# A change to a kernel

A Trainium2 kernel in raw Bass. Each change is traced through the code before it is run; then its result is given, and at the end why.

## The inputs

From the reference program:

~~~python
kernel_name = 'mk_gnn_ffn_d2_gnn_r8_ec4ae7'
~~~

The reference program's inputs, by name, type and shape:

~~~text
x: float32 [3125, 512]
src: int32 [53125]
dst: int32 [53125]
L0_gnn_Wk: float32 [512, 512]
L0_gnn_bk: float32 [512]
L0_gnn_Wq: float32 [512, 512]
L0_gnn_bq: float32 [512]
L0_gnn_Wv: float32 [512, 512]
L0_gnn_bv: float32 [512]
L0_gnn_Wff: float32 [512, 512]
L0_gnn_bff: float32 [512]
L0_ffn_Wa: float32 [3, 160, 160]
L0_ffn_ba: float32 [3, 160]
L0_ffn_Ws: float32 [3, 160, 160]
L0_ffn_bs: float32 [3, 160]
L1_gnn_W1: float32 [512, 512]
L1_gnn_b1: float32 [512]
L1_gnn_W2: float32 [512, 512]
L1_gnn_b2: float32 [512]
L1_gnn_W3: float32 [512, 512]
L1_gnn_b3: float32 [512]
L1_ffn_w_gate: float32 [1408, 512]
L1_ffn_w_up: float32 [1408, 512]
L1_ffn_w_down: float32 [512, 1408]
~~~

## The kernel

This version passes the check below. Parts that the changes do not touch are left out, as marked.

~~~python
from contextlib import ExitStack, contextmanager
import numpy as np
import concourse.bass as bass
from concourse import mybir
F32 = mybir.dt.float32
I32 = mybir.dt.int32
U32 = mybir.dt.uint32
F32R = mybir.dt.float32r
ALU = mybir.AluOpType
ACT = mybir.ActivationFunctionType
AX = mybir.AxisListType
P = 128
N, D = 3125, 512
T = 125
NT = N // T
KT = D // P
H, DH = 8, 64
E = 53125
EC = E // T
STEP = 256
U = 8
# ... lines 22 to 27 stand in the diff
GE = 160
FF = 1408
FT = FF // P
EPS = 1e-5
RNE = 12582912.0
def rows(i):
    return bass.ds(i * T, T)
def over(eng, count, *stages, peel=0):
    most = max(lag for lag, _ in stages)
    first = most + most % 2
    last = first + (count - peel - first) // 2 * 2
# ... lines 39 to 42 left out
    for n in range(first):
        items(n, n % 2)
    with eng.Fori(first, last - 1, 2) as n:
# ... lines 46 to 52 left out
def phase(nc, dmas=(), reached=0):
    with ExitStack() as stack:
        used = []
        def sem(name):
            used.append(stack.enter_context(nc.semaphore(name)))
            return used[-1]
        yield sem
        with nc.Block() as block:
            @block.sync
            def _(sp):
                for s in used:
                    sp.sem_clear(s)
            if dmas:
                @block.gpsimd
                def _(pool):
                    for s in dmas:
                        pool.wait_ge(s, reached)
                    pool.dma_reset()
                    for s in dmas:
                        pool.sem_clear(s)
class Chain:
    def __init__(self, eng, sem, per=0):
        self.eng, self.sem, self.per, self.base, self.n = eng, sem, per, 0, 0
    def start(self, i):
        self.base, self.n = i * self.per, 0
    def link(self, ins):
        self.n += 1
        ins.then_inc(self.sem, 1)
        self.eng.wait_ge(self.sem, self.base + self.n)
# ... lines 82 to 88 stand in the diff
    g_d = [dram("g0_d", [N, D]), dram("g1_d", [N, D])]
    wT_d = [dram("wgT_d", [P, KT, FF]), dram("wuT_d", [P, KT, FF]), dram("wdT_d", [P, FT, D])]
    with ExitStack() as whole:
        def sb_in(stack):
            return lambda name, shape, dt=F32: stack.enter_context(nc.sbuf_tensor(name, shape, dt))
        sb = sb_in(whole)
        landed = [whole.enter_context(nc.semaphore(f"landed{r}")) for r in range(RING)]
        ident = sb("ident", [P, P])
        eps = sb("eps", [P, 1])
        graph = ExitStack()
        gb = sb_in(graph)
        iota_t = gb("iota_t", [P, T])
        slot_src = gb("slot_src", [P, SC + AHEAD], U32)
# ... lines 102 to 106 left out
        nibble_w = nibble_weights(gb)
        deal = ExitStack()
        addr = sb_in(deal)("addr", [P, EC], U32)
        pair = sb_in(deal)("pair", [P, EC, 2], I32)
# ... lines 111 to 136 stand in the diff
            gcn_dense(nc, sb_in, n, ident, W, b, acc, dis, x2, g_d[(n + 1) % 2])
        gcn.close()
        graph.close()
        swiglu(nc, sb_in, ident, eps, wT_d, g_d[1], out)
def place_edges(nc, sb_in, c, x, src, dst, slots_d, nibble_w, Wa, ba, Ws, bs):
    ident, iota_t, slot_dst, step_tile, e9 = c["ident"], c["iota_t"], c["slot_dst"], c["step_tile"], c["e9"]
    x_sb, addr, pay = c["x_sb"], c["addr"], c["pair"]
    with phase(nc) as sem, ExitStack() as ph:
        sb = sb_in(ph)
# ... lines 146 to 162 left out
        end = sb("end", [P, NT])
# ... lines 164 to 173 left out
        blank_out, chain, cnt_ready, counted = sem("blank_out"), sem("deal_chain"), sem("cnt_ready"), sem("counted")
        tri0, id0, x_loaded = sem("tri0"), sem("id0"), sem("x_loaded")
        block = ph.enter_context(nc.Block())
        @block.sync
        def _(sp):
            sp.dma_start(edges[0:T, 0, :], src.rearrange("(p c) -> p c", p=T)).then_inc(edges_in, 16)
            sp.dma_start(edges[0:T, 1, :], dst.rearrange("(p c) -> p c", p=T)).then_inc(edges_in, 16)
            for t in range(0, NT, 5):
                sp.dma_start(x_sb[0:T, t * D:(t + 5) * D].rearrange("p (t d) -> p t d", d=D),
                             x[t * T:(t + 5) * T, :].rearrange("(t p) d -> p t d", p=T)).then_inc(x_loaded, 16)
            load_nibble_weights(nc, sp, nibble_w, nibble_in, Wa, ba, Ws, bs)
            sp.wait_ge(blank_ready, 2)
            sp.dma_start(slots_d.rearrange("(p c) two -> p c two", p=P), blank[:]).then_inc(blank_out, 16)
            sp.wait_ge(blank_out, 16)
            sp.wait_ge(x_loaded, 16 * (NT // 5))
        @block.gpsimd
        def _(pool):
            nc.gpsimd.iota(iota_i[:], [[1, T]], base=0, channel_multiplier=0).then_inc(pool_consts, 1)
            nc.gpsimd.iota(slot0_i[:], [[STEP, NS]], base=0, channel_multiplier=0).then_inc(pool_consts, 1)
            nc.gpsimd.memset(tri[:], 1.0).then_inc(tri0, 1)
            nc.gpsimd.memset(ident[:], 0.0).then_inc(id0, 1)
            pool.wait_ge(tri0, 1)
            nc.gpsimd.affine_select(out=tri[:], in_=tri[:], compare_op=ALU.is_gt, fill=0.0, base=0,
                                    pattern=[[1, P]], channel_multiplier=-1).then_inc(pool_consts, 1)
            pool.wait_ge(id0, 1)
            nc.gpsimd.affine_select(out=ident[:], in_=ident[:], compare_op=ALU.not_equal, fill=1.0, base=0,
                                    pattern=[[1, P]], channel_multiplier=-1).then_inc(pool_consts, 1)
        @block.tensor
        def _(pe):
            pe.wait_ge(pool_consts, 4)
            pe.wait_ge(nibble_in, nibble_loads)
            for q in range(2):
                for n, o, m in GE_PARTS:
                    for n2, o2, m2 in GE_PARTS:
                        t = nc.tensor.transpose(pw[0:m, q, n, o2:o2 + m2], nibble_w["w2n"][0:m2, q, n2, o:o + m],
                                                ident[0:m2, 0:m2])
            t.then_inc(w2_turned, 1)
            pe.wait_ge(cnt_ready, 2)
            nc.tensor.matmul(pcount[0:T, 0, 0:NT], tri[0:T, 0:T], cnt[0:T, :], start=True, stop=True)
            nc.tensor.matmul(pcount[0:T, 1, 0:NT], ones[0:T, 0:T], cnt[0:T, :],
                             start=True, stop=True).then_inc(counted, 1)
# ... lines 215 to 217 left out
            def link(ins):
                done[0] += 1
                ins.then_inc(chain, 1)
                dve.wait_ge(chain, done[0])
# ... lines 222 to 252 left out
                    nc.vector.tensor_copy(nibble_w["w2"][0:m, q, n, :], pw[0:m, q, n, 0:GE])
# ... lines 254 to 285 left out
def project(nc, sb_in, ident, eps, xq, Wq, bq, Wk, bk, Wv, bv, k_d, v_d,
            addr, pair, slots_d, slot_src, slot_dst, w_gate, w_up, w_down, wT_d,
            scattered):
    with phase(nc, [scattered], 16 * EC) as sem, ExitStack() as ph:
        sb = sb_in(ph)
# ... lines 291 to 296 left out
        back = sb("back", [P, SC, 2], I32)
# ... lines 298 to 308 left out
        b_in, chain, carrier = sem("bqkv_in"), sem("p1_chain"), sem("p1_carrier")
        staged, turn, baclanded = sem("staged"), sem("deal_turn"), sem("baclanded")
        whi_ready, wlo_ready, var_ready, std_ready, y_ready, yT_psum, hi_ready, lo_ready, m_ready, added = (
# ... lines 312 to 315 left out
        block = ph.enter_context(nc.Block())
# ... lines 317 to 392 left out
        def _(act):
            def root(i, s):
                act.wait_ge(var_ready, i + 1)
                nc.scalar.activation(std[0:T, s, :], mv[0:T, s, 1:2], ACT.Sqrt,
                                     bias=eps[0:T, :]).then_inc(std_ready, 1)
            def turn(i, s):
                act.wait_ge(yT_psum, i + 3)
                act.wait_ge(m_ready, 3 * i + 3)
                nc.scalar.copy(yT_hi[:, s, :], psT[:, s, 0:KT * T]).then_inc(hi_ready, 1)
            for n in range(3):
                act.wait_ge(w_in[n], 16)
                nc.scalar.copy(w_hi[:, n], w[:, n]).then_inc(whi_ready, 1)
            over(act, NT, (0, root), (1, turn))
            ternary.place(act)
        @block.tensor
        def _(pe):
            pe.sem_inc(yT_psum, 2)
            pe.sem_inc(m_ready, 6)
            def transposes(i, s):
# ... lines 412 to 416 left out
                t.then_inc(yT_psum, 1)
# ... lines 418 to 439 left out
def stage_index(nc, act, slot_src, index, i, u, consumed, index_ready):
    act.wait_ge(consumed, i + u + RING)
    nc.scalar.copy(index[:, u // RING % 2, :], slot_src[:, bass.ds((i + u) * 2, 2 * RING)]).then_inc(index_ready, 1)
def gather_steps(nc, pool, rows_d, index, index_ready, buf, consumed, turn, landed):
    with pool.Fori(0, NS - U + 1, U) as i:
        for u in range(U):
            if u % RING == 0:
                pool.wait_ge(index_ready, i // RING + u // RING + 1)
# ... lines 448 to 450 left out
            for h in range(2):
                col = 2 * (u % RING) + h
# ... lines 453 to 456 left out
def score_pass(nc, sb_in, ident, iota_t, slot_src, slot_dst, step_tile, e9, q_sb, k_d, landed):
    with phase(nc, landed, 32 * NS // RING) as sem, ExitStack() as ph:
        sb = sb_in(ph)
        index = sb("landeddex", [P, 2, 2 * RING], U32)
# ... lines 461 to 464 left out
        prod = sb("prod", [P, RING, 2 * D])
        psT = ph.enter_context(nc.psum_tensor("psT2", [P, 2, 512], F32))
        psQ = ph.enter_context(nc.psum_tensor("psQ2", [P, 2, 1024], F32))
        index_ready, turn, off_ready, oh_ready, ohT_psum, ohT_ready, q_ready, scored, reduced = (
            sem("p2_" + n) for n in ("index_ready", "turn", "off_ready", "oh_ready", "ohT_psum", "ohT_ready",
                                     "q_ready", "scored", "reduced"))
        block = ph.enter_context(nc.Block())
        @block.gpsimd
        def _(pool):
            gather_steps(nc, pool, k_d, index, index_ready, krows, scored, turn, landed)
        @block.scalar
        def _(act):
            act.sem_inc(ohT_ready, 2)
            def turn_onehots(s, b):
                act.wait_ge(ohT_psum, s + 3)
                act.wait_ge(q_ready, s + 1)
                nc.scalar.copy(ohT[0:T, b, :], psT[0:T, b, 0:2 * P]).then_inc(ohT_ready, 1)
            stage_index(nc, act, slot_src, index, 0, 0, scored, index_ready)
            for b in range(2):
                distances(nc, off, iota_t, slot_dst, b, b).then_inc(off_ready, 1)
                act.wait_ge(off_ready, b + 1)
                onehots(nc, oh, off, b).then_inc(oh_ready, 1)
# ... lines 487 to 494 stand in the diff
                    onehots(nc, oh, off, u % 2).then_inc(oh_ready, 1)
        @block.tensor
        def _(pe):
            pe.sem_inc(ohT_psum, 2)
            pe.sem_inc(q_ready, 2)
            def transposes(s, b):
                pe.wait_ge(oh_ready, s + 1)
                pe.wait_ge(ohT_ready, s + 1)
                for h in range(2):
                    t = nc.tensor.transpose(psT[0:T, b, h * P:(h + 1) * P], oh[:, b, h, :], ident[:])
                t.then_inc(ohT_psum, 1)
            transposes(0, 0)
            with pe.Fori(0, NS - U + 1, U) as i:
                for u in range(U):
                    s, b = i + u, u % 2
                    transposes(s + 1, (u + 1) % 2)
                    tile = pe.value_load(step_tile[0:1, bass.ds(s, 1)], min_val=0, max_val=NT - 1)
                    pe.wait_ge(ohT_ready, s + 3)
                    pe.wait_ge(scored, s + RING + 3)
                    for h in range(2):
                        t = nc.tensor.matmul(psQ[:, b, h * D:(h + 1) * D], ohT[0:T, b, h * P:(h + 1) * P],
                                             q_sb[0:T, bass.ds(tile * D, D)], start=True, stop=True)
                    t.then_inc(q_ready, 1)
        @block.vector
        def _(dve):
            dve.sem_inc(scored, 2 * RING)
            dve.sem_inc(reduced, RING)
            def multiply(i, u):
# ... lines 523 to 526 left out
                nc.vector.tensor_tensor(prod[:, r, :], psQ[:, u % 2, :], krows[:, r, :], ALU.mult).then_inc(scored, 1)
            def reduce(i, u):
                s = i + u
                dve.wait_ge(scored, s + 2 * RING + 1)
                nc.vector.tensor_reduce(chunk_pair(e9, s, H + 1)[:, :, 0:H],
                                        prod[:, u % RING, :].rearrange("p (c h d) -> p c h d", c=2, h=H),
                                        AX.X, ALU.add).then_inc(reduced, 1)
# ... lines 534 to 539 left out
def softmax_weights(nc, sb_in, slot_dst, e9, acc):
    with phase(nc) as sem, ExitStack() as ph:
        sb = sb_in(ph)
# ... lines 543 to 546 left out
        chain, most_ready, top_ready, shift_ready = sem("p3_chain"), sem("most"), sem("top"), sem("shift")
        scores = e9[:].rearrange("p (c w) -> p c w", w=H + 1)[:, :, 0:H]
        block = ph.enter_context(nc.Block())
        @block.vector
        def _(dve):
            c = Chain(dve, chain)
            c.link(nc.vector.tensor_scalar(empty[:], slot_dst[:, 0:SC], 0.0, -1e30, ALU.is_lt, ALU.mult))
            c.link(nc.vector.tensor_tensor(
                scores, scores, empty[:].rearrange("p (c w) -> p c w", w=1).to_broadcast([P, SC, H]), ALU.add))
            nc.vector.tensor_reduce(most[:], scores, AX.XY, ALU.max).then_inc(most_ready, 1)
            dve.wait_ge(top_ready, 1)
            nc.vector.tensor_scalar(shift[:], top[:], -(DH ** -0.5), 3.0, ALU.mult, ALU.add).then_inc(shift_ready, 1)
        @block.gpsimd
        def _(pool):
            nc.gpsimd.memset(acc[:], 0.0)
            pool.wait_ge(most_ready, 1)
            nc.gpsimd.partition_all_reduce(top[:], most[:], P, bass.bass_isa.ReduceOp.max).then_inc(top_ready, 1)
        @block.scalar
        def _(act):
            act.wait_ge(shift_ready, 1)
            nc.scalar.activation(scores, scores, ACT.Exp, bias=shift[:], scale=DH ** -0.5)
def aggregate(nc, sb_in, name, iota_t, slot_src, slot_dst, step_tile, rows_d, acc, e9, landed):
    width = AW if e9 is not None else D
    with phase(nc, landed, 32 * NS // RING) as sem, ExitStack() as ph:
        sb = sb_in(ph)
        index = sb(name + "_index", [P, 2, 2 * RING], U32)
# ... lines 573 to 577 left out
        index_ready, turn, off_ready, oh_ready, msg_ready, summed, added = (
            sem(f"{name}_{n}") for n in ("index_ready", "turn", "off_ready", "oh_ready", "msg_ready", "summed",
                                         "added"))
        used = summed if e9 is None else msg_ready
        block = ph.enter_context(nc.Block())
        @block.gpsimd
        def _(pool):
            gather_steps(nc, pool, rows_d, index, index_ready, got, used, turn, landed)
        @block.scalar
        def _(act):
            stage_index(nc, act, slot_src, index, 0, 0, used, index_ready)
            act.sem_inc(oh_ready, 1)
# ... lines 590 to 597 stand in the diff
                    act.wait_ge(summed, i + u + 2 * RING - 1)
                    onehots(nc, oh, off, u % 2).then_inc(oh_ready, 1)
        def arrived(eng, i, u):
            eng.wait_ge(landed[u % RING], i * (32 // RING) + 32 * (u // RING + 1))
        def weigh(dve, i, u):
            if e9 is not None:
# ... lines 604 to 606 left out
                nc.vector.tensor_tensor(
                    msg[:, u % RING, :].rearrange("p (c h d) -> p c h d", c=2, h=H),
                    got[:, u % RING, :].rearrange("p (c h d) -> p c h d", c=2, h=H),
                    chunk_pair(e9, s, H + 1)[:, :, 0:H].rearrange("p c (h o) -> p c h o", o=1).to_broadcast(
# ... lines 611 to 633 left out
        def _(dve):
            dve.sem_inc(added, 2)
            def add(i, u):
# ... lines 637 to 641 left out
                nc.vector.tensor_tensor(part, part, ps[0:T, b, 0:width], ALU.add).then_inc(added, 1)
# ... lines 643 to 654 left out
def after_attention(nc, sb_in, ident, eps, x, Wff, bff, nibble_w, acc, dis, x2, g_d):
    feat_stack = ExitStack()
    sb = sb_in(feat_stack)
# ... lines 658 to 661 left out
    res = sb("res", [P, NT, 2, 2, 2])
# ... lines 663 to 665 left out
def attention_out(nc, sb_in, ident, eps, x, Wff, bff, acc, dis, x2, nib, marks, opc):
    with phase(nc) as sem, ExitStack() as ph:
        sb = sb_in(ph)
# ... lines 669 to 689 left out
        w_in, whi_ready, wlo_ready, w16_ready, chain, chain1, chain3, carrier, deg_sqrt = (
# ... lines 691 to 693 left out
        att_ready, attT_psum, hi_ready, lo_ready, m_ready, xb_ready, x1_ready, var_ready, std_ready, x2_ready = (
# ... lines 695 to 698 left out
        block = ph.enter_context(nc.Block())
        @block.sync
        def _(sp):
            sp.dma_start(w[:], Wff.rearrange("(k p) n -> p k n", p=P)).then_inc(w_in, 16)
            sp.dma_start(b[:], bff.rearrange("(o n) -> o n", o=1).to_broadcast([P, D])).then_inc(w_in, 16)
            def load(i, s):
                sp.wait_ge(x1_ready, i + 1)
                sp.dma_start(xt[0:T, s, :], x[rows(i), :]).then_inc(x_in[s], 16)
            over(sp, NT, (0, load))
        @block.gpsimd
        def _(pool):
            nc.gpsimd.iota(w16_i[:], [[0, 4], [-1, 16]], base=16, channel_multiplier=0).then_inc(w16_ready, 1)
            pool.sem_inc(x2_ready, 2)
            pool.wait_ge(w_in, 32)
            def add_bias(i, s):
                pool.wait_ge(x_in[s], lap(i, s))
                pool.sem_inc(pool_carrier, 1)
                nc.gpsimd.tensor_tensor(xt[0:T, s, :], xt[0:T, s, :], b[0:T, :], ALU.add).then_inc(xb_ready, 1)
            def second_residual(i, s):
                pool.wait_ge(chain3, 3 * i + 2)
                pool.sem_inc(pool_carrier, 1)
                nc.gpsimd.tensor_tensor(x2[0:T, bass.ds(i * D, D)], x1[0:T, s, :], y[0:T, s, :],
                                        ALU.add).then_inc(x2_ready, 1)
            over(pool, NT, (0, add_bias), (1, second_residual))
        @block.scalar
        def _(act):
            act.wait_ge(w_in, 32)
            nc.scalar.copy(w_hi[:], w[:]).then_inc(whi_ready, 1)
            act.wait_ge(deg_sqrt, 1)
            nc.scalar.activation(dis[0:T, :], dis[0:T, :], ACT.Sqrt).then_inc(deg_sqrt, 1)
            def high(i, s):
                act.wait_ge(attT_psum, i + 3)
                act.wait_ge(m_ready, i + 1)
                nc.scalar.copy(attT_hi[:, s, :], psT[:, s, 0:KT * T]).then_inc(hi_ready, 1)
            def root(i, s):
                act.wait_ge(var_ready, i + 1)
                nc.scalar.activation(std[0:T, s, :], mv[0:T, s, 1:2], ACT.Sqrt, bias=eps[0:T, :]).then_inc(std_ready, 1)
            over(act, NT, (0, high), (2, root))
# ... lines 737 to 759 left out
        def _(dve):
# ... lines 761 to 786 left out
            def residual(i, s):
# ... lines 788 to 791 left out
                nc.vector.tensor_tensor(x1[0:T, s, :], psM[0:T, s, :], xt[0:T, s, :], ALU.add).then_inc(x1_ready, 1)
                dve.wait_ge(x1_ready, i + 3)
                c1.link(nc.vector.bn_stats(stats[0:T, s, :], x1[0:T, s, :]))
                dve.sem_inc(carrier, 1)
                nc.vector.bn_aggr(mv[0:T, s, :], stats[0:T, s, :]).then_inc(var_ready, 1)
                c1.end()
            def features(i, s):
                c3.start(i)
                dve.wait_ge(std_ready, i + 1)
# ... lines 801 to 814 left out
GE_PARTS = ((0, 0, P), (1, P, GE - P))
def nibble_weights(sb):
    return dict(w1=sb("w1", [P, 2, GE]), w2n=sb("w2n", [P, 2, 2, GE]),
                w2=sb("w2", [P, 2, 2, GE]),
                w3=sb("w3", [P, 2, 2, 2]),
                b2=sb("b2", [P, 2, 2]),
                b3=sb("b3", [P, 2, 2]))
def load_nibble_weights(nc, sp, weights, w_in, Wa, ba, Ws, bs):
    w1, w2n, w3, b2, b3 = (weights[k] for k in ("w1", "w2n", "w3", "b2", "b3"))
    with nc.allow_non_contiguous_dma(reason="a few columns of small weights"):
        for q, (W, bias) in enumerate(((Wa, ba), (Ws, bs))):
            for r, f in ((0, 0), (1, 1), (2, 35), (3, 36)):
                sp.dma_start(w1[r:r + 1, q, :], W[0, :, f:f + 1].rearrange("o d -> d o")).then_inc(w_in, 16)
            sp.dma_start(w1[4:5, q, :], bias[0:1, :]).then_inc(w_in, 16)
            for n, o, m in GE_PARTS:
                sp.dma_start(w2n[0:m, q, n, :], W[1, o:o + m, :]).then_inc(w_in, 16)
                sp.dma_start(w3[0:m, q, n, :], W[2, 100:102, o:o + m].rearrange("o d -> d o")).then_inc(w_in, 16)
                sp.dma_start(b2[0:m, q, n:n + 1], bias[1:2, o:o + m].rearrange("o d -> d o")).then_inc(w_in, 16)
            sp.dma_start(b3[:, q, :], bias[2:3, 100:102].to_broadcast([P, 2])).then_inc(w_in, 16)
    return 2 * (5 + 6 + 1)
def nibble_pipelines(nc, sb_in, ident, weights, nib, opc, res):
    G = 2
    C = G * 2 * T
    NG = -(-NT // G)
    def tiles_of(g):
        return NT - (NG - 1) * G if isinstance(g, int) and g == NG - 1 else G
    with phase(nc) as sem, ExitStack() as ph:
        sb = sb_in(ph)
        set_ = sb("nib_set", [P, NT, 4])
        val = sb("nib_val", [P, NT, 4])
        feat = sb("feat", [P, NT + 1, 2, 5])
        w1, w2, w3, b2, b3 = (weights[k] for k in ("w1", "w2", "w3", "b2", "b3"))
        fst = sb("fst", [P, 2, G * 2, 5])
# ... lines 848 to 864 stand in the diff
            c.link(nc.vector.tensor_tensor(val[0:T], val[0:T], set_[0:T], ALU.mult))
            for a in range(2):
                c.link(nc.vector.tensor_copy(feat[0:T, 0:NT, :, a], val[0:T, :, 2 * a:2 * a + 2]))
            for p in range(2):
                c.link(nc.vector.tensor_copy(feat[0:T, 0:NT, p, 2:4], opc[0:T]))
            def stage(g, s):
                dve.wait_ge(f_psum, g + 1)
                k = tiles_of(g)
# ... lines 873 to 890 stand in the diff
                act.wait_ge(f_psum, g + 3)
                act.wait_ge(l1, 2 * g + 2)
                cols = tiles_of(g) * 2 * T
                nc.scalar.copy(fT[0:5, s, 0:cols], psF[0:5, 0:cols]).then_inc(f_ready, 1)
            def layer1(q):
                def rectify(g, s):
                    act.wait_ge(l1, 2 * g + q + 5)
                    cols = tiles_of(g) * 2 * T
                    for n, o, m in GE_PARTS:
                        t = nc.scalar.activation(h1[0:m, s, q, n, 0:cols], ps1[0:m, q, n, 0:cols], ACT.Relu)
                    t.then_inc(r1, 1)
                return rectify
            def layer2(q):
                def rectify(g, s):
                    act.wait_ge(l2, 2 * g + q + 1)
                    cols = tiles_of(g) * 2 * T
                    for n, o, m in GE_PARTS:
                        t = nc.scalar.activation(h2[0:m, s, q, n, 0:cols], ps2[0:m, n, 0:cols], ACT.Relu,
# ... lines 909 to 915 stand in the diff
            pe.sem_inc(l1, 4)
            pe.sem_inc(f_ready, 1)
            pe.sem_inc(r1, 2)
            pe.sem_inc(r2, 1)
            pe.sem_inc(r3, 1)
            def features(g, s):
                pe.wait_ge(staged, g + 1)
                pe.wait_ge(f_ready, g + 1)
                for j in range(tiles_of(g) * 2):
                    t = nc.tensor.transpose(psF[0:5, j * T:(j + 1) * T], fst[0:T, s, j, :], ident[0:T, 0:T])
                t.then_inc(f_psum, 1)
            def layer1(q):
                def products(g, s):
                    pe.wait_ge(f_ready, g + 2)
# ... lines 930 to 936 stand in the diff
            def layer2(q):
                def products(g, s):
                    cols = tiles_of(g) * 2 * T
                    pe.wait_ge(r1, 2 * g + q + 3)
# ... lines 941 to 965 stand in the diff
        madd = sb("madd", [P, NT])
        msub = sb("msub", [P, NT])
        not_add = sb("not_add", [P, NT])
# ... lines 969 to 974 left out
        carry = sb("carry", [P, NT])
        stats = sb("stats6", [P, 2, 6])
        mv = sb("mv6", [P, 2, 2])
# ... lines 978 to 985 stand in the diff
            nc.gpsimd.iota(iota16_i[:], [[1, 16]], base=0, channel_multiplier=0).then_inc(i_ready, 1)
        @block.sync
        def _(sp):
            def store(i, s):
                sp.wait_ge(g_ready, i + 1)
                sp.dma_start(g_d[rows(i), :], acc[0:T, bass.ds(i * AW, D)]).then_inc(g_out, 16)
            over(sp, NT, (0, store))
            sp.wait_ge(g_out, 16 * NT)
        @block.scalar
        def _(act):
            def root(i, s):
                act.wait_ge(var_ready, i + 1)
                nc.scalar.activation(std[0:T, s, :], mv[0:T, s, 1:2], ACT.Sqrt, bias=eps[0:T, :]).then_inc(std_ready, 1)
            over(act, NT, (0, root))
        @block.vector
        def _(dve):
            c = Chain(dve, chain)
            v = nc.vector
            m0, m1, m2 = (marks[0:T, :, j] for j in range(3))
            c.link(v.tensor_tensor(madd[0:T], m0, m1, ALU.mult))
            c.link(v.tensor_scalar(not_add[0:T], m1, -1.0, 1.0, ALU.mult, ALU.add))
            c.link(v.tensor_tensor(msub[0:T], m0, m2, ALU.mult))
            c.link(v.tensor_tensor(msub[0:T], msub[0:T], not_add[0:T], ALU.mult))
            for m, q, to in ((madd, 0, pick), (msub, 1, tmp)):
                c.link(v.tensor_tensor(to[0:T], res[0:T, :, q].rearrange("p t a b -> p t (a b)"),
                                       m[0:T].rearrange("p (t o) -> p t o", o=1).to_broadcast([T, NT, 4]), ALU.mult))
            c.link(v.tensor_tensor(pick[0:T], pick[0:T], tmp[0:T], ALU.add))
            c.link(v.tensor_tensor(twice[0:T], madd[0:T], msub[0:T], ALU.add))
# ... lines 1014 to 1033 left out
            def statistics(i, s):
                c2.start(i)
                c2.link(v.bn_stats(stats[0:T, s, :], x2[0:T, bass.ds(i * D, D)]))
                dve.sem_inc(carrier, 1)
                v.bn_aggr(mv[0:T, s, :], stats[0:T, s, :]).then_inc(var_ready, 1)
                c2.end()
            def normalize(i, s):
                c3.start(i)
                dve.wait_ge(std_ready, i + 1)
                c3.link(v.reciprocal(rstd[0:T, s, :], std[0:T, s, :]))
                c3.link(v.tensor_tensor(rstd[0:T, s, :], rstd[0:T, s, :], dis[0:T, bass.ds(i, 1)], ALU.mult))
                v.tensor_scalar(acc[0:T, bass.ds(i * AW, D)], x2[0:T, bass.ds(i * D, D)], mv[0:T, s, 0:1],
                                rstd[0:T, s, 0:1], ALU.subtract, ALU.mult).then_inc(g_ready, 1)
# ... lines 1047 to 1052 left out
def gcn_dense(nc, sb_in, n, ident, W, b, acc, dis, x2, g_d):
    last = n == 2
    with phase(nc) as sem, ExitStack() as ph:
        sb = sb_in(ph)
# ... lines 1057 to 1066 left out
        w_in, whi_ready, wlo_ready, z_ready, zT_psum, hi_ready, lo_ready, m_ready, h_ready, g_ready = (
            sem(f"g{n}_{k}") for k in ("w_in", "whi_ready", "wlo_ready", "z_ready", "zT_psum", "hi_ready", "lo_ready",
                                       "m_ready", "h_ready", "g_ready"))
        g_out, carrier = [sem(f"g{n}_out0"), sem(f"g{n}_out1")], sem(f"g{n}_carrier")
        block = ph.enter_context(nc.Block())
        @block.sync
        def _(sp):
            sp.dma_start(w[:], W.rearrange("(k p) n -> p k n", p=P)).then_inc(w_in, 16)
            sp.dma_start(bias[:], b.rearrange("(o n) -> o n", o=1).to_broadcast([P, D])).then_inc(w_in, 16)
            def store(i, s):
                if last:
                    sp.wait_ge(g_ready, i + 1)
                    sp.dma_start(g_d[rows(i), :], h[0:T, s, :]).then_inc(g_out[s], 16)
                else:
                    sp.wait_ge(g_ready, i + 3)
                    sp.dma_start(g_d[rows(i), :], acc[0:T, bass.ds(i * AW, D)]).then_inc(g_out[s], 16)
            over(sp, NT, (0, store))
            granted = 16 if last else 0
            sp.wait_ge(g_out[0], 16 * (NT // 2 + 1) + granted)
            sp.wait_ge(g_out[1], 16 * (NT // 2) + granted)
        @block.gpsimd
        def _(pool):
            def take(i, s):
                pool.wait_ge(zT_psum, i + 1)
                pool.sem_inc(carrier, 1)
                nc.gpsimd.tensor_copy(z[0:T, s, :], acc[0:T, bass.ds(i * AW, D)]).then_inc(z_ready, 1)
            over(pool, NT, (0, take))
# ... lines 1094 to 1157 left out
class Ternary:
    PG = 4
    def __init__(self, nc, sem, sb, ph, ident, w_gate, w_up, w_down, wT_d):
        self.nc, self.ident = nc, ident
# ... lines 1162 to 1170 left out
        self.chain, self.quantized, self.turned, self.placed, self.carrier, self.blank = (
            sem("t_" + k) for k in ("chain", "quantized", "turned", "placed", "carrier", "blank"))
        self.w_in, self.w_out = [sem("t_in0"), sem("t_in1")], [sem("t_out0"), sem("t_out1")]
    def each(self, eng, *stages):
        first = 0
# ... lines 1176 to 1225 left out
    def transpose(self, pe):
        def piece(n, s, run, m):
            pe.wait_ge(self.quantized, n + 1)
            pe.wait_ge(self.placed, n + 1)
            for g in range(run[3]):
                t = self.nc.tensor.transpose(self.ps[:, s, g * P:(g + 1) * P], self.w[:, s, g * P:(g + 1) * P],
                                             self.ident[:])
            t.then_inc(self.turned, 1)
        self.each(pe, (0, piece))
    def place(self, act):
# ... lines 1236 to 1238 left out
        def piece(n, s, run, m):
# ... lines 1240 to 1242 left out
            self.nc.scalar.copy(self.wT[:, s, 0:wide], self.ps[:, s, 0:wide]).then_inc(self.placed, 1)
        self.each(act, (0, piece))
def swiglu(nc, sb_in, ident, eps, wT_d, x3_d, out):
    G = 3
    C = G * T + G * T % 2
    NG = NT // G
    RAW, QF = 4, FF // 2
    EARLY_F = 4
    with phase(nc) as sem, ExitStack() as ph:
        sb = sb_in(ph)
# ... lines 1253 to 1259 left out
        yT = [sb("yT_hi", [P, KT, C], F32R), sb("yT_lo", [P, KT, C], F32R)]
        sg = sb("sg", [P, 2, C])
        hid = sb("hid", [P, 2, C])
        hT = [sb("hT_hi", [P, FT, C], F32R), sb("hT_lo", [P, FT, C], F32R)]
        raw = sb("w_raw", [P, RAW, QF])
        psT = ph.enter_context(nc.psum_tensor("psT8", [P, 512], F32))
        psG = ph.enter_context(nc.psum_tensor("psG", [P, 2, 512], F32))
        psU = ph.enter_context(nc.psum_tensor("psU", [P, 2, 512], F32))
# ... lines 1268 to 1277 stand in the diff
            return t[:].rearrange("p a b -> p (a b)")[:, q * QF:(q + 1) * QF]
        block = ph.enter_context(nc.Block())
        def over_groups(eng, group):
            cols = T + T % 2
            group(0, G, C, G)
            with eng.Fori(1, NG - 1) as g:
                group(g, G, C, G)
            group(NG - 1, G, C, NT - NG * G)
            group(NG, NT - NG * G, cols, 0)
        @block.sync
        def _(sp):
            def load_weights(some):
                for n in some:
                    w, q = pieces[n]
                    if n >= RAW:
                        sp.wait_ge(wlo, n - RAW + 1)
                    sp.dma_start(raw[:, n % RAW, :], part(wT_d[w], q)).then_inc(w_in[n % RAW], 16)
            def load(g, tiles):
                for j in range(tiles):
                    sp.wait_ge(yT_psum, g * G + j + 1)
                    sp.dma_start(xt[0:T, j, :], x3_d[rows(g * G + j), :]).then_inc(x_in[j], 16)
            def group(g, tiles, cols, following):
# ... lines 1300 to 1305 left out
                for j in range(tiles):
                    sp.wait_ge(o_ready, g * G + j + G + 1)
# ... lines 1308 to 1313 left out
            for j in range(G):
                sp.wait_ge(o_out[j], 16 * (NG + (2 if j < NT - NG * G else 1)))
        @block.vector
        def _(dve):
            c1, c2 = Chain(dve, chain1, 1), Chain(dve, chain2, 2)
            def split_weights(n):
                w, q = pieces[n]
                dve.wait_ge(whi, n + 1)
                nc.vector.tensor_tensor(part(wT[w][1], q), raw[:, n % RAW, :], part(wT[w][0], q).bitcast(F32),
                                        ALU.subtract).then_inc(wlo, 1)
            def statistics(g, tiles):
                for j in range(tiles):
# ... lines 1326 to 1328 left out
                    dve.sem_inc(carrier, 1)
                    nc.vector.bn_aggr(mv[0:T, j, :], stats[0:T, j, :]).then_inc(var_ready, 1)
                    c1.end()
            def normalize(g, tiles):
                for j in range(tiles):
                    c2.start(g * G + j)
                    dve.wait_ge(std_ready, g * G + j + 1)
# ... lines 1336 to 1339 left out
            def low_y(g, j):
                dve.wait_ge(yhi, g * G + j + 1)
                nc.vector.tensor_tensor(
                    yT[1][:, :, j * T:(j + 1) * T], psT[:, 0:KT * T].rearrange("p (k t) -> p k t", k=KT),
                    yT[0][:, :, j * T:(j + 1) * T].bitcast(F32), ALU.subtract).then_inc(ylo, 1)
            def group(g, tiles, cols, following):
                def low(f):
                    n, s = g * FT + f, f % 2
                    dve.wait_ge(hhi, n + 1)
                    nc.vector.tensor_tensor(hT[1][:, f, 0:cols], hid[:, s, 0:cols],
                                            hT[0][:, f, 0:cols].bitcast(F32), ALU.subtract).then_inc(hlo, 1)
                for f in range(FT):
                    n, s = g * FT + f, f % 2
                    dve.wait_ge(sig, n + 1)
# ... lines 1354 to 1387 left out
        def _(act):
# ... lines 1389 to 1397 left out
            def high_y(g, tiles):
                for j in range(tiles):
                    act.wait_ge(yT_psum, g * G + j + G + 1)
                    nc.scalar.copy(yT[0][:, :, j * T:(j + 1) * T],
                                   psT[:, 0:KT * T].rearrange("p (k t) -> p k t", k=KT)).then_inc(yhi, 1)
            def group(g, tiles, cols, following):
                def high(f):
                    act.wait_ge(prod, g * FT + f + 3)
                    nc.scalar.copy(hT[0][:, f, 0:cols], hid[:, f % 2, 0:cols]).then_inc(hhi, 1)
                for f in range(FT):
                    n, s = g * FT + f, f % 2
                    act.wait_ge(gu, n + 1)
                    act.wait_ge(prod, n + 1)
                    nc.scalar.activation(sg[:, s, 0:cols], psG[:, s, 0:cols], ACT.Silu).then_inc(sig, 1)
# ... lines 1412 to 1420 left out
            act.wait_ge(cleared, 2)
# ... lines 1422 to 1426 left out
        def _(pe):
            pe.sem_inc(yT_psum, G)
            def transposes(g, j):
                i = g * G + j
                pe.wait_ge(chain2, 2 * i + 2)
                if not isinstance(i, int) or i:
                    pe.wait_ge(ylo, i)
# ... lines 1434 to 1436 left out
                t.then_inc(yT_psum, 1)
            def group(g, tiles, cols, following):
                pe.wait_ge(ylo, g * G + tiles)
                for f in range(FT):
                    n, s = g * FT + f, f % 2
                    pe.wait_ge(prod, n + 1)
# ... lines 1443 to 1446 left out
                    t.then_inc(gu, 1)
                if isinstance(g, int) and g == 0:
                    pe.wait_ge(wlo, len(pieces))
                for j in range(G):
                    if j < following:
                        transposes(g + 1, j)
                    if j == 0:
                        pe.wait_ge(hlo, g * FT + FT + 2)
                    if j < tiles:
                        pe.wait_ge(o_ready, g * G + j + 1)
# ... lines 1457 to 1459 left out
                        t.then_inc(d_ready, 1)
            for j in range(G):
                transposes(0, j)
            pe.wait_ge(wlo, early)
# ... lines 1464 to 1467 left out
def kernel(**inputs):
# ... lines 1469 to 1472 left out
    for name in _INS:
        a = np.ascontiguousarray(inputs[name])
        arrays[f"in_{name}"] = a
        args.append(nc.dram_tensor(f"in_{name}", a.shape, mybir.dt.from_np(a.dtype), kind="ExternalInput").ap())
    out = nc.dram_tensor("out", (N, D), F32, kind="ExternalOutput").ap()
    build(nc, *args, out)
    r = run_bass_kernel_spmd(nc, [arrays], core_ids=[0])
    return r.results[0]["out"]
~~~

## The check

Each version is built for the chip and then run in the instruction-level simulator with its race detector on. The run must end, and the outputs must be finite and agree with the reference within bounds. A version can fail by a data race, a semaphore race, a deadlock, NaN or inf, wrong values, a read of memory that it has not written, or a refusal by the build. The simulator fills memory that was never written with NaN and refuses most reads of bytes that still belong to an earlier tile. The race detector takes semaphore waits and drains, with what follows from them, as order. Queue order serves between TensorE's matmuls and transposes, except in the row-tile case below; on another engine it does not order a compute instruction's write after an earlier compute instruction's read, whatever the distance. It also counts as data races, when nothing orders them, two engines on one PSUM bank and 32-partition quadrant, reads included; two matmuls from different row tiles of one tiling mode into one bank and quadrant; and two Pool instructions in which different Q7 cores both read or both write the same 16 partitions, the cores being counted from each operand's start partition. A wait on an engine's compute instruction covers its earlier compute instructions. Most reads of SBUF or PSUM bytes last written under another tensor's name are refused, padding included.

## Change 1, to the kernel above

~~~diff
--- before.py
+++ after.py
@@ -22,6 +22,7 @@
 RING = 4
 NS = -(-((E + NT * (STEP - 1)) // STEP) // U) * U
 SC = NS * STEP // P
+STAGE = 2
 AHEAD = 2 * RING
 SCAT = 25
 AW = D + H + 1
@@ -82,7 +83,7 @@
     def end(self):
         assert self.n == self.per, (self.n, self.per)
 def build(nc, x, src, dst, Wk, bk, Wq, bq, Wv, bv, Wff, bff, Wa, ba, Ws, bs,
-          W1, b1, W2, b2, W3, b3, w_gate, w_up, w_down, out, stop_after=99):
+          W1, b1, W2, b2, W3, b3, w_gate, w_up, w_down, out):
     dram = lambda name, shape, dt=F32: nc.dram_tensor(name, shape, dt, kind="Internal").ap()
     slots_d = dram("slots_d", [P * SC, 2], I32)
     k_d, v_d = dram("k_d", [N, D]), dram("v_d", [N, D])
@@ -111,26 +112,16 @@
         place_edges(nc, sb_in, dict(ident=ident, eps=eps, iota_t=iota_t, slot_src=slot_src, slot_dst=slot_dst,
                                     step_tile=step_tile, e9=e9, x_sb=acc, addr=addr, pair=pair), x, src, dst, slots_d,
                     nibble_w, Wa, ba, Ws, bs)
-        if stop_after == 0:
-            return
         project(nc, sb_in, ident, eps, acc, Wq, bq, Wk, bk, Wv, bv, k_d, v_d,
                 addr, pair, slots_d, slot_src, slot_dst, w_gate, w_up, w_down, wT_d,
                 landed[0])
         deal.close()
-        if stop_after == 1:
-            return
         score_pass(nc, sb_in, ident, iota_t, slot_src, slot_dst, step_tile, e9, acc, k_d, landed)
-        if stop_after == 2:
-            return
         softmax_weights(nc, sb_in, slot_dst, e9, acc)
         aggregate(nc, sb_in, "att", iota_t, slot_src, slot_dst, step_tile, v_d, acc, e9, landed)
-        if stop_after == 3:
-            return
         gcn = ExitStack()
         x2 = sb_in(gcn)("x2", [P, NT * D])
         after_attention(nc, sb_in, ident, eps, x, Wff, bff, nibble_w, acc, dis, x2, g_d[0])
-        if stop_after == 4:
-            return
         for n, (W, b) in enumerate(((W1, b1), (W2, b2), (W3, b3))):
             aggregate(nc, sb_in, f"gcn{n}", iota_t, slot_src, slot_dst, step_tile, g_d[n % 2], acc, None,
                       landed)
@@ -487,8 +478,8 @@
             turn_onehots(0, 0)
             with act.Fori(0, NS - U + 1, U) as i:
                 for u in range(U):
-                    if u % RING == 0:
-                        stage_index(nc, act, slot_src, index, i, u + RING, scored, index_ready)
+                    if u % RING == STAGE:
+                        stage_index(nc, act, slot_src, index, i, u - STAGE + RING, scored, index_ready)
                     distances(nc, off, iota_t, slot_dst, i + u + 2, u % 2).then_inc(off_ready, 1)
                     turn_onehots(i + u + 1, (u + 1) % 2)
                     act.wait_ge(off_ready, i + u + 3)
@@ -590,8 +581,8 @@
             distances(nc, off, iota_t, slot_dst, 0, 0).then_inc(off_ready, 1)
             with act.Fori(0, NS - U + 1, U) as i:
                 for u in range(U):
-                    if u % RING == 0:
-                        stage_index(nc, act, slot_src, index, i, u + RING, used, index_ready)
+                    if u % RING == STAGE:
+                        stage_index(nc, act, slot_src, index, i, u - STAGE + RING, used, index_ready)
                     act.wait_ge(oh_ready, i + u + 1)
                     distances(nc, off, iota_t, slot_dst, i + u + 1, (u + 1) % 2).then_inc(off_ready, 1)
                     act.wait_ge(off_ready, i + u + 1)
@@ -848,17 +839,36 @@
         fT = sb("fT", [P, 2, C])
         h1 = sb("h1", [P, 2, 2, 2, C])
         h2 = sb("h2", [P, 2, 2, 2, C])
+        w1p = sb("w1p", [P, 2, GE])
+        w3p = sb("w3p", [P, 2, 2, 4])
+        r3T = sb("r3T", [4, NT * 2 * T])
         psF = ph.enter_context(nc.psum_tensor("psF", [P, 512], F32))
         ps1 = ph.enter_context(nc.psum_tensor("ps1", [P, 2, 2, 512], F32))
         ps2 = ph.enter_context(nc.psum_tensor("ps2", [P, 2, 512], F32))
         ps3 = ph.enter_context(nc.psum_tensor("ps3", [P, 512], F32))
         chain = sem("p5_chain")
-        staged, f_psum, f_ready, l1, r1, l2, r2, l3, r3 = (
-            sem("p5_" + n) for n in ("staged", "f_psum", "f_ready", "l1", "r1", "l2", "r2", "l3", "r3"))
+        padded, staged, f_psum, f_ready, w3_ready, l1, r1, l2, r2, l3, r3, r_psum = (
+            sem("p5_" + n) for n in ("padded", "staged", "f_psum", "f_ready", "w3_ready", "l1", "r1", "l2", "r2", "l3",
+                                     "r3", "r_psum"))
         block = ph.enter_context(nc.Block())
+        @block.gpsimd
+        def _(pool):
+            nc.gpsimd.memset(w1p[:], 0.0).then_inc(padded, 1)
+            nc.gpsimd.memset(fT[:], 0.0).then_inc(padded, 1)
+            pool.wait_ge(padded, 1)
+            nc.gpsimd.tensor_copy(w1p[0:5], w1[0:5]).then_inc(padded, 1)
+            nc.gpsimd.memset(h1[:, :, :, 1, :], 0.0).then_inc(padded, 1)
+            nc.gpsimd.memset(h2[:, :, :, 1, :], 0.0).then_inc(padded, 1)
         @block.vector
         def _(dve):
             c = Chain(dve, chain)
+            for first, end in ((GE - P, 64), (64, P)):
+                nc.vector.memset(w2[first:end, :, 1, :], 0.0)
+            c.link(nc.vector.memset(w3p[:], 0.0))
+            for q in range(2):
+                for n, o, m in GE_PARTS:
+                    t = nc.vector.tensor_copy(w3p[0:m, q, n, 2 * q:2 * q + 2], w3[0:m, q, n, :])
+            t.then_inc(w3_ready, 1)
             c.link(nc.vector.memset(feat[:], 1.0))
             c.link(nc.vector.tensor_scalar(set_[0:T], nib[0:T], 0.0, None, ALU.is_gt))
             c.link(nc.vector.tensor_scalar(val[0:T], nib[0:T], -1.0, 16.0, ALU.mult, ALU.add))
@@ -873,18 +883,14 @@
                 nc.vector.tensor_copy(fst[0:T, s, 0:k * 2, :].rearrange("p (t q) f -> p t (q f)", q=2),
                                       feat[0:T, bass.ds(g * G, k), :, :].rearrange("p t q f -> p t (q f)")
                                       ).then_inc(staged, 1)
-            def results(g, s):
-                dve.wait_ge(l3, g + 1)
-                k = tiles_of(g)
-                for q in range(2):
-                    for p in range(2):
-                        o = (q * 2 + p) * G * 2
-                        t = nc.vector.tensor_tensor(
-                            res[0:T, bass.ds(g * G, k), q, p, :],
-                            ps3[0:T, o:o + k * 2].rearrange("p (t r) -> p t r", t=k),
-                            b3[0:T, q, :].rearrange("p (o r) -> p o r", o=1).to_broadcast([T, k, 2]), ALU.add)
-                t.then_inc(r3, 1)
-            over(dve, NG, (0, stage), (4, results), peel=1)
+            over(dve, NG, (0, stage), peel=1)
+            dve.wait_ge(r_psum, 1)
+            back = psF[0:T, 0:NT * 8].rearrange("p (t a q r) -> p t a q r", a=2, q=2, r=2)
+            for q in range(2):
+                for a in range(2):
+                    nc.vector.tensor_tensor(res[0:T, :, q, a, :], back[:, :, a, q, :],
+                                            b3[0:T, q, :].rearrange("p (o r) -> p o r", o=1).to_broadcast([T, NT, 2]),
+                                            ALU.add)
         @block.scalar
         def _(act):
             def features(g, s):
@@ -909,7 +915,13 @@
                                                  bias=b2[0:m, q, n:n + 1])
                     t.then_inc(r2, 1)
                 return rectify
-            over(act, NG, (0, features), (1, layer1(0)), (2, layer2(0)), (1, layer1(1)), (2, layer2(1)), peel=1)
+            def results(g, s):
+                act.wait_ge(l3, g + 1)
+                cols = tiles_of(g) * 2 * T
+                nc.scalar.copy(r3T[:, bass.ds(g * C, cols)], ps3[0:4, 0:cols]).then_inc(r3, 1)
+            act.wait_ge(padded, 5)
+            over(act, NG, (0, features), (4, results), (1, layer1(0)), (2, layer2(0)), (1, layer1(1)),
+                 (2, layer2(1)), peel=1)
         @block.tensor
         def _(pe):
             pe.sem_inc(f_psum, 2)
@@ -930,7 +942,7 @@
                     pe.wait_ge(r1, 2 * g + q + 1)
                     cols = tiles_of(g) * 2 * T
                     for n, o, m in GE_PARTS:
-                        t = nc.tensor.matmul(ps1[0:m, q, n, 0:cols], w1[0:5, q, o:o + m], fT[0:5, s, 0:cols],
+                        t = nc.tensor.matmul(ps1[0:m, q, n, 0:cols], w1p[:, q, o:o + m], fT[:, s, 0:cols],
                                              start=True, stop=True)
                     t.then_inc(l1, 1)
                 return products
@@ -941,25 +953,27 @@
                     pe.wait_ge(r2, 2 * g + q + 1)
                     for n, o, m in GE_PARTS:
                         for n1, o1, m1 in GE_PARTS:
-                            t = nc.tensor.matmul(ps2[0:m, n, 0:cols], w2[0:m1, q, n1, o:o + m],
-                                                 h1[0:m1, s, q, n1, 0:cols], start=(n1 == 0), stop=(n1 == 1))
+                            t = nc.tensor.matmul(ps2[0:m, n, 0:cols], w2[:, q, n1, o:o + m],
+                                                 h1[:, s, q, n1, 0:cols], start=(n1 == 0), stop=(n1 == 1))
                     t.then_inc(l2, 1)
                 return products
             def layer3(g, s):
-                k = tiles_of(g)
+                cols = tiles_of(g) * 2 * T
                 pe.wait_ge(r2, 2 * g + 3)
                 pe.wait_ge(r3, g + 1)
                 for q in range(2):
-                    for p in range(2):
-                        for j in range(k):
-                            col = ((q * 2 + p) * G + j) * 2
-                            for n, o, m in GE_PARTS:
-                                t = nc.tensor.matmul(ps3[0:T, col:col + 2],
-                                                     h2[0:m, s, q, n, (j * 2 + p) * T:(j * 2 + p + 1) * T],
-                                                     w3[0:m, q, n, :], start=(n == 0), stop=(n == 1))
+                    for n, o, m in GE_PARTS:
+                        t = nc.tensor.matmul(ps3[0:4, 0:cols], w3p[:, q, n, :], h2[:, s, q, n, 0:cols],
+                                             start=(q + n == 0), stop=(q + n == 2))
                 t.then_inc(l3, 1)
+            pe.wait_ge(w3_ready, 1)
+            pe.wait_ge(padded, 5)
             over(pe, NG, (0, features), (1, layer1(0)), (2, layer2(0)), (1, layer1(1)), (2, layer2(1)), (3, layer3),
                  peel=1)
+            pe.wait_ge(r3, NG + 1)
+            for n in range(NT * 2):
+                t = nc.tensor.transpose(psF[0:T, n * 4:(n + 1) * 4], r3T[:, n * T:(n + 1) * T], ident[0:4, 0:4])
+            t.then_inc(r_psum, 1)
 def alu_out(nc, sb_in, eps, marks, res, acc, dis, x2, g_d):
     with phase(nc) as sem, ExitStack() as ph:
         sb = sb_in(ph)
@@ -978,8 +992,8 @@
         std = sb("std6", [P, 2, 1])
         rstd = sb("rstd6", [P, 2, 1])
         i_ready, chain, chain2, chain3, carrier, var_ready, std_ready, g_ready, g_out = (
-            sem("p6_" + n) for n in ("iota_ready", "chain", "chain2", "chain3", "carrier", "var_ready", "std_ready", "g_ready",
-                                     "g_out"))
+            sem("p6_" + n) for n in ("iota_ready", "chain", "chain2", "chain3", "carrier", "var_ready", "std_ready",
+                                     "g_ready", "g_out"))
         block = ph.enter_context(nc.Block())
         @block.gpsimd
         def _(pool):
@@ -1268,10 +1282,10 @@
         psD = ph.enter_context(nc.psum_tensor("psD", [P, G, 512], F32))
         x_in, r_in, o_out = ([sem(f"f_{k}{j}") for j in range(G)] for k in ("x_in", "r_in", "o_out"))
         w_in = [sem(f"f_w_in{r}") for r in range(RAW)]
-        (chain1, chain2, carrier, cleared, whi, wlo, var_ready, std_ready, yT_psum, yhi, ylo, gu, sig, prod, hhi, hlo, d_ready,
-         o_ready) = (sem("f_" + k) for k in (
-             "chain1", "chain2", "carrier", "cleared", "whi", "wlo", "var_ready", "std_ready", "yT_psum", "yhi", "ylo", "gu",
-             "sig", "prod", "hhi", "hlo", "d_ready", "o_ready"))
+        (chain1, chain2, carrier, cleared, whi, wlo, var_ready, std_ready, yT_psum, yhi, ylo, gu, sig, prod, hhi, hlo,
+         d_ready, o_ready) = (sem("f_" + k) for k in (
+             "chain1", "chain2", "carrier", "cleared", "whi", "wlo", "var_ready", "std_ready", "yT_psum", "yhi", "ylo",
+             "gu", "sig", "prod", "hhi", "hlo", "d_ready", "o_ready"))
         pieces = [(w, q) for w in range(3) for q in range(KT * FF // QF)]
         early = len(pieces) // 3 * 2
         def part(t, q):
~~~

### Trace

1. Hunks in order.
 - `STAGE = 2` is a new constant.
 - `stop_after` and its returns go.
 - `score_pass` and `aggregate`: `stage_index` moves from `u % RING == 0` to `u % RING == STAGE`, with argument `u - STAGE + RING` (`index`, `index_ready`, `scored`/`used`).
 - `nibble_pipelines` allocations: new SBUF `w1p`, `w3p`, `r3T` and new semaphores `padded`, `w3_ready`, `r_psum`.
 - New Pool block: zeros `w1p`, `fT` and half of `h1` and `h2`, and copies `w1`.
 - DVE: zeros part of `w2`, fills `w3p`, loses pipelined `results`, gains a final read of `psF` into `res`.
 - ACT: gains `results` (ps3 to `r3T`) at lag 4 and a wait on `padded`.
 - PE: K becomes 128 in layers 1 and 2, layer 3 is transposed to 4 rows, and a tail of 50 transposes is added.
 - The remaining hunks are line wrapping.

2. `stop_after`: `kernel` calls `build(nc, *args, out)`, so the default was in use and no return was taken. Nothing else changes.

3. Staging in `score_pass`. NS = 240 and SC = 480. At u=2 the call uses u'=4, at u=6 u'=8, the same arguments as before, two steps later. Slots are u'//4%2 = 1, then 0, as before.
 - Is the overwritten index slot free? The wait is `scored >= i+u'+4`. With seed 8 it needs i+u'-4 real multiplies; for u'=4 that is i, so steps up to i-1 have consumed the gathers that read slot 1.
 - Last trip: i=232, u=6 reads `slot_src` columns 480..487 of 488, inside.

4. Can the later staging starve the gather? Gathers of steps i+4..i+7 need the index staged at ACT step i+2. Before reaching it, ACT has run `turn_onehots(i+2)`, which waits `q_ready >= i+3`, or i+1 real, the matmul of step i. That matmul waits `scored >= i+7`, i-1 real multiplies. Only gathers up to i-2 are needed, from an earlier index. No cycle.

5. `aggregate`: ACT step s waits `summed >= s+7`. The seed is in omitted lines. With seed 8 it means sums up to s-2, and even one step tighter, step i+2 needs only gathers up to i+1, staged at step i-2. Gather i+4 is first needed around step i+5 or i+6, after staging at i+2. The staging wait itself keeps its old threshold, and its uses up to i-1 rest on onehots already issued. The move delays a copy without a circular wait.

6. Space in `nibble_pipelines`. New bytes per partition: `w1p` 1280, `w3p` 64, `r3T` 25·2·125·4 = 25000. Large residents: `acc` about 52100, `x2` 51200, `e9` about 17300, `h1` and `h2` 16000 each, `fT` 4000, nibble weights about 6500, indices and small tiles near 10000. The sum is near 199500, against about 208 KiB usable. Some allocations are omitted, but the visible estimate leaves about 13 KB. PSUM remains 1+4+2+1 = 8 banks.

7. Pool block. Five increments of `padded`: two memsets, copy, two memsets; ACT and PE wait 5.
 - Does `pool.wait_ge(padded, 1)` risk being met by the `fT` memset instead of `w1p`'s? Each Q7 core handles Pool instructions in order and an instruction completes only when all eight cores are done (the Trainium skill's GPSIMD Engine Reference), so the second cannot complete before the first. The count 1 means `w1p` is zeroed.
 - The copy covers `w1[0:5]`, and every row 0..4 and column was loaded. All Pool operands start at partition 0, so cores keep their own partitions, and none is in PSUM.

8. Uninitialised rows for K=128. `fT` is zeroed everywhere and ACT writes rows 0..4 only after `padded >= 5`. `h1[:, s, q, 1]` rows 32..127 stay zero, since ACT writes rows 0..31; n=0 is written on all 128 rows for the columns read. `h2` is alike. `w2` n=1: rows 0..31 come from `place_edges`, and DVE memsets rows 32..63 and 64..127, legal start partitions. PE waits `w3_ready`, raised by a later DVE instruction, which covers those memsets.
 - `w3p` is zeroed with a linked wait, then four copies fill columns 2q..2q+1; the last copy raises `w3_ready`.

9. Layer 3 arithmetic. G=2, C=500, NG=13. Order (q,n): (0,0) start, (0,1), (1,0), (1,1) stop, since q+n==2 only there. One group occupies `ps3`, output [4, 500], 2000 bytes in one bank. The zero columns of `w3p` make row 2q+r receive only pipeline q. Values match.

10. `r3T` layout. Group g writes columns g·500 on; g=12 writes 6000..6249, exactly 6250. Within a group j = t·2+p, so transpose n = tile·2+p fills `psF` columns n·4+q·2+r. `back` splits columns as t·8+a·4+q·2+r, identical. `res[:, q, a, :]` then takes `b3[q]`, as the removed code did. Each DVE add has a single PSUM input.

11. Pipeline order. DVE's `over` has most=0, first=0, last=12; group 12 is peeled. ACT has most=4, first=4, last=4+8=12, so n=12..16 are static and `tiles_of(12)` gives 1. The epilogue lines are omitted, but PE already uses unequal lags with `peel`.
 - ACT iteration n: `features(n)` then `results(n-4)`, waiting l3 >= n-3, from PE iteration n-1. PE iteration n-1 needs `layer2(1)(n-3)` with r2 >= 2(n-3)+2, or 2(n-3)+1 real, which ACT provides in iteration n-1. `layer3(n-4)` needs r3 >= n-3, with seed 1 results 0..n-5, ACT iteration n-1.
 - First: `results(0)` at n=4 needs `layer3(0)` at PE n=3, whose r3 >= 1 is the seed. Last: `results(12)` at n=16 follows `layer3(12)` at PE n=15. No cycle.

12. Removed DVE `results` took the l3 wait; ACT now has it, and PE's r3 wait guards `ps3` before rewriting. `h2` reuse: rectify(g) waits on `l2` of g, PE iteration g+2, after `layer3(g-2)` at g+1, and PE matmuls complete in order. So that slot is free.

13. Tail. PE waits r3 >= 14 = seed 1 + 13 ACT copies. Those follow every ACT read of `psF`, so rewriting `psF` collides with nobody. DVE reads `psF` only after `r_psum`. The source is 4 rows with `ident[0:4,0:4]`, all written. The block end orders `res` for `alu_out`, as with the unsignalled final activation of `softmax_weights`.

14. Weighing: no fault was found. The riskiest new access is the PE reading full 128-row operands that others padded; `pe.wait_ge(padded, 5)` with `pe.wait_ge(w3_ready, 1)` closes it. The remaining doubt lies in the partly hidden SBUF total and the omitted `over` epilogue. The forecast is a pass.

Verdict before the run: it passes the check (chance of passing: 87 in 100).

### Result

The version passed the check.

## Why change 1 passed

A near version read memory that it had not written, or went out of bounds:

~~~text
RuntimeError: Attempt to read data for sbuf tensor w3 (id: 18) accessed memory that's partially uninitialized
~~~

From that version to this one (the hunks that bear on the fault; 9 others are left out):

~~~diff
--- before.py
+++ after.py
@@ -859,14 +848,25 @@
         ps3 = ph.enter_context(nc.psum_tensor("ps3", [P, 512], F32))
         chain = sem("p5_chain")
-        staged, f_psum, f_ready, w3_ready, l1, r1, l2, r2, l3, r3, r_psum = (
-            sem("p5_" + n) for n in ("staged", "f_psum", "f_ready", "w3_ready", "l1", "r1", "l2", "r2", "l3", "r3",
-                                     "r_psum"))
+        padded, staged, f_psum, f_ready, w3_ready, l1, r1, l2, r2, l3, r3, r_psum = (
+            sem("p5_" + n) for n in ("padded", "staged", "f_psum", "f_ready", "w3_ready", "l1", "r1", "l2", "r2", "l3",
+                                     "r3", "r_psum"))
         block = ph.enter_context(nc.Block())
+        @block.gpsimd
+        def _(pool):
+            nc.gpsimd.memset(w1p[:], 0.0).then_inc(padded, 1)
+            nc.gpsimd.memset(fT[:], 0.0).then_inc(padded, 1)
+            pool.wait_ge(padded, 1)
+            nc.gpsimd.tensor_copy(w1p[0:5], w1[0:5]).then_inc(padded, 1)
+            nc.gpsimd.memset(h1[:, :, :, 1, :], 0.0).then_inc(padded, 1)
+            nc.gpsimd.memset(h2[:, :, :, 1, :], 0.0).then_inc(padded, 1)
         @block.vector
         def _(dve):
             c = Chain(dve, chain)
+            for first, end in ((GE - P, 64), (64, P)):
+                nc.vector.memset(w2[first:end, :, 1, :], 0.0)
             c.link(nc.vector.memset(w3p[:], 0.0))
             for q in range(2):
-                t = nc.vector.tensor_copy(w3p[:, q, :, 2 * q:2 * q + 2], w3[:, q])
+                for n, o, m in GE_PARTS:
+                    t = nc.vector.tensor_copy(w3p[0:m, q, n, 2 * q:2 * q + 2], w3[0:m, q, n, :])
             t.then_inc(w3_ready, 1)
             c.link(nc.vector.memset(feat[:], 1.0))
@@ -962,8 +964,9 @@
                 for q in range(2):
                     for n, o, m in GE_PARTS:
-                        t = nc.tensor.matmul(ps3[0:4, 0:cols], w3p[0:m, q, n, :], h2[0:m, s, q, n, 0:cols],
+                        t = nc.tensor.matmul(ps3[0:4, 0:cols], w3p[:, q, n, :], h2[:, s, q, n, 0:cols],
                                              start=(q + n == 0), stop=(q + n == 2))
                 t.then_inc(l3, 1)
             pe.wait_ge(w3_ready, 1)
+            pe.wait_ge(padded, 5)
             over(pe, NG, (0, features), (1, layer1(0)), (2, layer2(0)), (1, layer1(1)), (2, layer2(1)), (3, layer3),
                  peel=1)
~~~

The rule comes from the message: a `tensor_copy` read touching unwritten bytes of a named SBUF tensor is refused. `load_nibble_weights` fills `w3` by `w3[0:m, q, n, :]`, with m = 128 for n = 0 and m = 32 for n = 1, so rows 32 to 127 of the n = 1 half are never written in the printed code.

The near version copied `w3[:, q]`, all 128 rows of both halves, which fits its message about `w3` being partially uninitialized. The message names the tensor and only that line differs in how `w3` is read, so the tie is tight.

Here `nc.vector.tensor_copy(w3p[0:m, q, n, 2 * q:2 * q + 2], w3[0:m, q, n, :])` reads only the loaded rows, and `c.link(nc.vector.memset(w3p[:], 0.0))` has already zeroed the rest. That matters more in this version, because `layer3` now reads `w3p[:, q, n, :]` on all 128 rows; the near one read `w3p[0:m, q, n, :]`.

The other widened operands are covered likewise: `w1p` and `fT` are zeroed whole, the n = 1 halves of `h1` and `h2` are zeroed, and rows 32 to 127 of the n = 1 half of `w2` are zeroed. `pe.wait_ge(w3_ready, 1)` and `pe.wait_ge(padded, 5)` order these before the products. Chip behaviour of either version: not run.

The trace in hindsight. Step 8 decided it by tracing who fills the padded rows, but it never checked that the copies' source rows of `w3` were loaded, the point on which the near version failed.

Step 3 is false in "NS = 240 and SC = 480": 59500 // 256 = 232, so NS = 232 and SC = 464. The last trip is i = 224, not "i=232", and reads columns 464 to 471 of 472, still inside. Step 6's "`e9` about 17300" inherits this: 464 · 9 · 4 = 16704.

Step 5 rests on the left-out seed, step 6 on left-out allocations, step 11 on the left-out end of `over`. The pass settles the space doubt, and the hang doubt in the simulator.

To carry over. When matmul operands are widened to all 128 rows through padded copies, check both that every row of the padded buffer is written first and that each copy reads only the rows its source tensor was loaded with.
